# A change to a kernel

A Trainium2 kernel in Tile for eight cores. Each change is traced through the code before it is run; then its result is given, and at the end why.

## The inputs

From the reference program:

~~~python
kernel_name = 'mk_seq_preln_d1_jaxref_r4_b820ba'
~~~

The reference program's inputs, by name, type and shape, before any split over the cores:

~~~text
L0_attn_x: bfloat16 [4, 1024, 256]
L0_attn_wq: bfloat16 [256, 256]
L0_attn_bq: bfloat16 [256]
L0_attn_wk: bfloat16 [256, 256]
L0_attn_bk: bfloat16 [256]
L0_attn_wv: bfloat16 [256, 256]
L0_attn_bv: bfloat16 [256]
L0_attn_wo: bfloat16 [256, 256]
L0_attn_bo: bfloat16 [256]
L0_ffn_wqkv: bfloat16 [2, 256, 1536]
L0_ffn_q_scale: bfloat16 [2, 64]
L0_ffn_k_scale: bfloat16 [2, 64]
L0_ffn_wo: bfloat16 [2, 512, 256]
L0_ffn_ln_g: bfloat16 [2, 256]
L0_ffn_ln_b: bfloat16 [2, 256]
L0_ffn_w1: bfloat16 [2, 256, 1364]
L0_ffn_b1: bfloat16 [2, 1364]
L0_ffn_w2: bfloat16 [2, 682, 256]
L0_ffn_b2: bfloat16 [2, 256]
~~~

## The kernel

This version passes the check below.

~~~python
import numpy as np
import ml_dtypes
import concourse.bass as bass
import concourse.tile as tile
from concourse import mybir
from concourse.libnrt import (
    PhysicalAddress,
    get_dma_mask_from_physical,
    logical_to_physical_core_id,
)
F32 = mybir.dt.float32
BF = mybir.dt.bfloat16
AF = mybir.ActivationFunctionType
OP = mybir.AluOpType
POOL = mybir.EngineType.Pool
GROUPS = [list(range(8))]
HID = 682
C0 = 32
NT = C0 + 640
LN2 = float(np.log(2.0))
def input_shard_spec():
    hb = "hbm"
    return {
        "L0_attn_x": (("core_a", "core_b"), None, None),
        "L0_attn_wq": (None, hb),
        "L0_attn_wk": (None, hb),
        "L0_attn_wv": (None, hb),
        "L0_attn_bq": (hb,),
        "L0_attn_bk": (hb,),
        "L0_attn_bv": (hb,),
    }
def _bf(a):
    return np.ascontiguousarray(a.astype(np.float32)).astype(ml_dtypes.bfloat16)
def _consts():
    p = np.arange(128)
    ident = np.eye(128)
    ones = np.full((128, 128), 1.0 / 256.0)
    blk = (p[:, None] // 32 == np.arange(4)[None, :]).astype(np.float64)
    one_col = np.ones((128, 128))
    key, qry = p[:, None], p[None, :]
    mask = np.concatenate([np.where(key >= qry, 0.0, -1e9), np.where(key <= qry, 0.0, -1e9)], axis=1)
    cap = np.where(key <= qry, 3e38, 0.0)
    fixed = np.concatenate([ident, ones, blk, one_col, mask, cap], axis=1)
    half = np.arange(0, 64, 2, dtype=np.float64)
    inv_freq = 1.0 / 10000.0 ** (half / 64.0)
    t = np.arange(-128, 512, dtype=np.float64)
    ang = inv_freq[:, None] * t[None, :]
    base = (half + 0.4 * 64) / (1.4 * 64)
    sc = base[:, None] ** ((t[None, :] - 192.0) / 64.0)
    tab = np.stack(
        [np.cos(ang) * sc * 8.0, np.sin(ang) * sc * 8.0, np.cos(ang) / sc, np.sin(ang) / sc], axis=1
    )
    tab = np.tile(tab, (4, 1, 1))
    hsel = np.zeros((128, 8))
    hsel[p, p // 16] = 1.0
    hm = np.zeros((8, 128, 1))
    hm[1::2] = 1.0
    return _bf(fixed), _bf(tab), hsel.astype(np.float32), hm.astype(np.float32)
def _peer(arm, rank):
    base = arm.logical - arm.logical % 8
    phys = logical_to_physical_core_id(base + rank, arm.node_id_4, trn_type="TRN2")
    pa = PhysicalAddress.from_phys(phys)
    return pa, get_dma_mask_from_physical(arm.pa.phys, phys)
def kernel(tc, ins, outs):
    nc = tc.nc
    c_fix, c_tab, c_hsel, c_hm = _consts()
    consts = (
        nc.inline_tensor(c_fix, "c_fix"), nc.inline_tensor(c_tab, "c_tab"),
        nc.inline_tensor(c_hsel, "c_hsel"), nc.inline_tensor(c_hm, "c_hm"),
    )
    pid = nc.sync.partition_id()
    par = nc.sync.snap(pid % 2)
    with tc.sbuf_pool(name="guard", bufs=1) as gp:
        bad = _program(tc, ins, outs, consts, pid, par, gp, False)
        again = nc.values_load(bad, min_val=0, max_val=1024)
        with tc.If(again != 0):
            _program(tc, ins, outs, consts, pid, par, gp, True)
def _program(tc, ins, outs, consts, pid, par, gp, safe):
    nc = tc.nc
    V, A, P, T, S = nc.vector, nc.scalar, nc.gpsimd, nc.tensor, nc.sync
    x, out = ins["L0_attn_x"], outs[0]
    d_fix, d_tab, d_hsel, d_hm = consts
    from contextlib import ExitStack
    es = ExitStack()
    cp = es.enter_context(tc.sbuf_pool(name="const", bufs=1))
    wk2 = es.enter_context(tc.sbuf_pool(name="work", bufs=2))
    wk5 = es.enter_context(tc.sbuf_pool(name="work5", bufs=5))
    wk4 = es.enter_context(tc.sbuf_pool(name="work4", bufs=4))
    psS = es.enter_context(tc.psum_pool(name="psS", bufs=2))
    ps3 = es.enter_context(tc.psum_pool(name="ps3", bufs=3))
    psA = es.enter_context(tc.psum_pool(name="psA", bufs=1))
    def pS():
        return psS.tile([128, 2, 512], F32, name="pS")
    def pm(shape=None, dt=F32):
        return ps3.tile(shape or [128, 512], dt, name="pm", tag="m")
    pq = pm
    A.preload_act_table_set("natural_log_exp_and_others")
    inv = None if safe else gp.tile([128, 128], F32, name="inv")
    xt = cp.tile([128, 8, 256], BF, name="xt")
    xv = x[0].rearrange("(w p) d -> p w d", p=128)
    fix = cp.tile([128, 772], BF, name="fix")
    ident, ones, blk, onec = fix[:, 0:128], fix[:, 128:256], fix[:, 256:260], fix[:, 260:388]
    maskt = fix[:, 388:644]
    causal = fix[:, 644:772]
    wa = cp.tile([128, 3, 2, 128], BF, name="wa")
    for j in range(4):
        S.dma_start(out=xt[:, 2 * j : 2 * j + 2, :], in_=xv[:, 2 * j : 2 * j + 2, :])
    A.dma_start(out=fix[:], in_=d_fix[:, :])
    for i, n in enumerate(("wq", "wk", "wv")):
        A.dma_start(out=wa[:, i], in_=ins["L0_attn_" + n][:, :].rearrange("(c p) d -> p c d", p=128))
    vrow = cp.tile([1, 5120], BF, name="vrow", tag="vg")
    voff = {}
    cur = 0
    for n in ("attn_bq", "attn_bk", "attn_bo", "ffn_q_scale", "ffn_k_scale", "ffn_ln_g", "ffn_ln_b", "ffn_b2", "ffn_b1"):
        ap = ins["L0_" + n]
        size = int(np.prod(ap.shape))
        src = ap[:] if len(ap.shape) == 1 else ap[:, :].flatten()
        (P if n in ("attn_bq", "attn_bk") else S).dma_start(out=vrow[0:1, cur : cur + size], in_=src.unsqueeze(0))
        voff[n] = cur
        cur += size
    bvb = cp.tile([128, 128], BF, name="bvb")
    P.dma_start(out=bvb[:], in_=ins["L0_attn_bv"][:].unsqueeze(0).to_broadcast([128, 128]))
    hsel = cp.tile([128, 8], F32, name="hsel")
    P.dma_start(out=hsel[:], in_=d_hsel[:, :])
    hm = cp.tile([128, 1], F32, name="hm")
    S.dma_start(out=hm[:], in_=d_hm[bass.ds(pid, 1), :, :].rearrange("o p f -> (o p) f"))
    xo = cp.tile([128, 5, 256], BF, name="xo")
    S.dma_start(out=xo[:, 0, :], in_=x[0, bass.ds(par * 384, 128), :])
    S.dma_start(
        out=xo[:, 1:5, :], in_=x[0, bass.ds(par * 512, 512), :].rearrange("(w p) d -> p w d", p=128)
    )
    xrow = cp.tile([1, 256], BF, name="xrow")
    S.dma_start(out=xrow[:], in_=x[0, bass.ds(par * 383, 1), :])
    woa = cp.tile([128, 2, 256], BF, name="woa")
    S.dma_start(out=woa[:], in_=ins["L0_attn_wo"][:, :].rearrange("(c p) d -> p c d", p=128))
    wv = cp.tile([128, 2, 2, 512], BF, name="wv")
    wtmp = [cp.tile([128, 2, 1024], BF, name=f"wtmp{l}", tag="wtmp") for l in range(2)]
    wo = cp.tile([128, 2, 4, 256], BF, name="wo")
    w1 = cp.tile([128, 2, 2, 1364], BF, name="w1")
    w2 = cp.tile([128, 2, 6, 256], BF, name="w2")
    tab = cp.tile([128, 4, 640], BF, name="tab")
    S.dma_start(out=tab[:], in_=d_tab[:, :, :])
    for l in range(2):
        wsrc = ins["L0_ffn_wqkv"][l].rearrange("(c p) d -> p c d", p=128)
        if l == 0:
            S.dma_start(out=wtmp[0][:], in_=wsrc[:, :, 0:1024])
        S.dma_start(out=wv[:, l], in_=wsrc[:, :, 1024:1536])
        S.dma_start(out=w1[:, l], in_=ins["L0_ffn_w1"][l].rearrange("(c p) d -> p c d", p=128))
        S.dma_start(out=wo[:, l], in_=ins["L0_ffn_wo"][l].rearrange("(c p) d -> p c d", p=128))
        S.dma_start(
            out=w2[:, l, 0:5], in_=ins["L0_ffn_w2"][l, 0:640, :].rearrange("(c p) d -> p c d", p=128)
        )
        S.dma_start(out=w2[0:42, l, 5], in_=ins["L0_ffn_w2"][l, 640:682, :])
    def col(dst, off, width=128, start=True, stop=True):
        T.matmul(dst, lhsT=vrow[0:1, off : off + width], rhs=onec[0:1, 0:1], start=start, stop=stop)
    ca = cp.tile([128, 4], F32, name="ca")
    pc = pm([128, 4])
    col(pc[:, 0:1], voff["attn_bq"])
    col(pc[:, 1:2], voff["attn_bk"])
    col(pc[:, 2:3], voff["attn_bo"])
    col(pc[:, 3:4], voff["attn_bo"] + 128)
    V.tensor_scalar(out=ca[:, 0:1], in0=pc[:, 0:1], scalar1=0.25, scalar2=None, op0=OP.mult)
    V.tensor_copy(out=ca[:, 1:4], in_=pc[:, 1:4])
    eps = cp.tile([128, 1], F32, name="eps")
    V.memset(eps[:], 1e-5)
    rb = cp.tile([128, 1], F32, name="rb")
    V.memset(rb[:], 8.0 * LN2)
    mhalf = cp.tile([128, 1], F32, name="mhalf")
    V.memset(mhalf[:], -0.5)
    va = cp.tile([128, 8, 8, 17], BF, name="va")
    P.memset(va[:], 1.0)
    zt = cp.tile([128, 2, 1024], BF, name="zt")
    kT = cp.tile([128, 1024], BF, name="kT")
    qv = cp.tile([128, 8, 1024], BF, name="qv", tag="qv")
    def prologue(b):
        for j in (2 * b, 2 * b + 1):
            mv = wk2.tile([128, 2, 2], F32, name="mv")
            for i in range(2):
                st = wk2.tile([128, 6], F32, name="st")
                V.bn_stats(out=st[:], in_=xt[:, 2 * j + i, :])
                V.bn_aggr(out=mv[:, i, :], in_=st[:])
            rs = wk2.tile([128, 2], F32, name="rs")
            A.activation(out=rs[:], in_=mv[:, :, 1], func=AF.Ln, bias=eps[:])
            A.activation(out=rs[:], in_=rs[:], func=AF.Exp, scale=-0.5)
            zp = pm([128, 2, 256], BF)
            for i in range(2):
                z = wk2.tile([128, 256], BF, name="z")
                V.tensor_scalar(
                    out=z[:], in0=xt[:, 2 * j + i, :], scalar1=mv[:, i, 0:1], scalar2=rs[:, i : i + 1],
                    op0=OP.subtract, op1=OP.mult,
                )
                for c in range(2):
                    T.transpose(
                        out=zp[:, c, i * 128 : i * 128 + 128], in_=z[:, c * 128 : c * 128 + 128], identity=ident
                    )
            A.copy(out=zt[:, :, j * 256 : j * 256 + 256], in_=zp[:])
        sl = slice(b * 512, b * 512 + 512)
        pk = pq()
        for c in range(2):
            T.matmul(pk[:], lhsT=wa[:, 1, c, :], rhs=zt[:, c, sl], start=c == 0, stop=c == 1)
        A.activation(out=kT[:, sl], in_=pk[:], func=AF.Identity, bias=ca[:, 1:2])
        pqq = pq()
        for c in range(2):
            T.matmul(pqq[:], lhsT=wa[:, 0, c, :], rhs=zt[:, c, sl], start=c == 0, stop=c == 1)
        qt = wk2.tile([128, 512], BF, name="qt")
        A.activation(out=qt[:], in_=pqq[:], func=AF.Identity, bias=ca[:, 0:1], scale=0.25)
        for v in range(8):
            V.tensor_scalar(
                out=qv[:, v, b * 512 + 256 : b * 512 + 512], in0=qt[:, 256:512], scalar1=hsel[:, v : v + 1],
                scalar2=None, op0=OP.mult,
            )
        for v in range(8):
            P.tensor_scalar(
                out=qv[:, v, b * 512 : b * 512 + 256], in0=qt[:, 0:256], scalar1=hsel[:, v : v + 1], scalar2=1.0,
                op0=OP.mult, op1=OP.mult,
            )
        pv = pm([128, 4, 128])
        for i in range(4):
            w = b * 4 + i
            for c in range(2):
                T.matmul(
                    pv[:, i, :], lhsT=zt[:, c, w * 128 : w * 128 + 128], rhs=wa[:, 2, c, :], start=c == 0, stop=c == 1
                )
        V.tensor_tensor(
            out=va[:, b * 4 : b * 4 + 4, :, 0:16],
            in0=pv[:].rearrange("p w (h d) -> p w h d", d=16),
            in1=bvb[:].rearrange("p (h d) -> p h d", d=16).unsqueeze(1).to_broadcast([128, 4, 8, 16]),
            op=OP.add,
        )
    ot_own = cp.tile([128, 1024], BF, name="ot_own")
    acc = {}
    def stir(ap, n, rhs=None):
        for _ in range(n):
            T.matmul(ap, lhsT=ident, rhs=fix[:, 0 : ap.shape[-1]] if rhs is None else rhs, start=True, stop=True, skip_group_check=True)
    def warm(n):
        t = pS()
        for i in range(n):
            stir(t[:, i % 2, :], 1)
    def max_a(qi):
        mx = wk2.tile([128, 8], F32, name="mx")
        n = 128 * qi + 128
        for h in range(8):
            s = pS()
            q = qv[:, h, qi * 128 : qi * 128 + 128]
            flat = s[:].rearrange("p j m -> p (j m)")
            for k0 in range(0, n, 512):
                k1 = min(n, k0 + 512)
                T.matmul(flat[:, k0:k1], lhsT=q, rhs=kT[:, k0:k1], start=True, stop=True)
            T.matmul(flat[:, n - 128 : n], lhsT=maskt[:, 128:256], rhs=ident, start=False, stop=True, skip_group_check=True)
            V.tensor_reduce(out=mx[:, h : h + 1], in_=flat[:, 0:n], axis=mybir.AxisListType.X, op=OP.max)
            V.tensor_scalar(
                out=hn[0][:, h // 4, 128 * (h % 4) : 128 * (h % 4) + 128], in0=ident,
                scalar1=mx[:, h : h + 1], scalar2=-1.0, op0=OP.mult, op1=OP.mult,
            )
    def scores_a(qi, kb):
        if safe and kb == qi:
            max_a(qi)
        s = pS()
        for j in range(2):
            T.matmul(
                s[:, j, :].rearrange("p (v q) -> p v q", v=4), lhsT=kT[:, kb * 128 : kb * 128 + 128],
                rhs=qv[:, 4 * j : 4 * j + 4, qi * 128 : qi * 128 + 128], start=True, stop=not safe,
            )
            if safe:
                if qi == kb:
                    T.matmul(
                        s[:, j, :].rearrange("p (v q) -> p v q", v=4), lhsT=ident,
                        rhs=maskt[:, 128:256].unsqueeze(1).to_broadcast([128, 4, 128]), start=False, stop=False,
                    )
                T.matmul(s[:, j, :], lhsT=onec, rhs=hn[0][:, j, 0:512], start=False, stop=True)
        pe = wk4.tile([128, 8, 128], BF, name="pe", tag="pex")
        A.activation(out=pe[:], in_=s[:].rearrange("p j (v q) -> p (j v) q", v=4), func=AF.Exp)
        if qi == kb:
            V.tensor_tensor(out=pe[:], in0=pe[:], in1=causal.unsqueeze(1).to_broadcast([128, 8, 128]), op=OP.min)
        return pe
    def values_a(pe, qi, kb):
        if qi not in acc:
            acc[qi] = (psA.tile([128, 8, 17], F32, name="pa", tag="pa"), [0])
        po, count = acc[qi]
        for h in range(8):
            T.matmul(
                po[:, h, :], lhsT=pe[:, h, :], rhs=va[:, kb, h, :], start=count[0] == 0, stop=count[0] >= 8 * qi,
                skip_group_check=True,
            )
            count[0] += 1
        if count[0] == 8 * (qi + 1):
            finish_a(qi, po)
            del acc[qi]
    def finish_a(qi, po):
        rc = wk2.tile([128, 8], F32, name="rc")[:] if safe else inv[:, 8 * qi : 8 * qi + 8]
        V.reciprocal(out=rc, in_=po[:, :, 16])
        on = wk2.tile([128, 8, 16], BF, name="on")
        V.tensor_tensor(
            out=on[:], in0=po[:, :, 0:16], in1=rc.unsqueeze(2).to_broadcast([128, 8, 16]), op=OP.mult
        )
        op_ = pq([128, 128], BF)
        T.transpose(out=op_[:], in_=on[:].rearrange("p h d -> p (h d)"), identity=ident)
        V.tensor_copy(out=ot_own[:, qi * 128 : qi * 128 + 128], in_=op_[:])
    ot_own = cp.tile([128, 1024], BF, name="ot_own")
    pending = []
    blocks = [(qi, kb) for qi in (3, 2, 0, 4, 1, 5, 6, 7) for kb in [qi] + list(range(qi))]
    def attend_a(n, flush=False):
        for _ in range(n):
            qi, kb = blocks.pop(0)
            pending.append((scores_a(qi, kb), qi, kb))
            if len(pending) > 2:
                values_a(*pending.pop(0))
        while flush and pending:
            values_a(*pending.pop(0))
    ot = cp.tile([128, 2, NT], BF, name="ot")
    P.memset(ot[:, :, 0 : C0 + 128], 0.0)
    def exchange_a(w):
        here = slice(C0 + 128 * w, C0 + 128 * w + 128)
        shared = [ot[:, :, here]]
        if w == 1:
            shared.append(ot[:, :, 0 : C0 + 128])
        with tc.collective(replica_groups=GROUPS, shared_outs=shared, sems=1, alternate_barrier_sems=True) as cc:
            (sem,) = cc.sems
            for arm in tc.SwitchCoreId([POOL]):
                r = arm.logical % 8
                h = r % 2
                def parts(dst):
                    g = w - 1 + 4 * (dst % 2)
                    out_ = [(here, slice(128 * g, 128 * g + 128))]
                    if w == 1 and dst % 2:
                        out_.append((slice(0, C0 + 128), slice(384 - C0, 512)))
                    return out_
                n = 0
                for dst in (r ^ 1, r):
                    pa, mask = _peer(arm, dst)
                    for d, s_ in parts(dst):
                        cc.remote_dma(
                            ot[:, h, d], ot_own[:, s_], remote_sem=sem, pid=pa.pnc, routing_id=pa.rid,
                            dma_engine_mask=mask,
                        )
                    n += _peer_mask(arm, dst, r) * len(parts(r))
                cc.wait_inc(sem, n, acquire=shared)
    lc = []
    rot = cp.tile([128, 2, 2, 2, 2, 640], BF, name="rot", tag="big")
    qsx = cp.tile([1, 2, 2, 2, 4, 32], BF, name="qsx")
    wp = cp.tile([128, 2, 2, 4, 2, 4, 32], BF, name="wp")
    def layer_constants(l):
        if l == 0:
            for i, n in enumerate(("ffn_q_scale", "ffn_k_scale")):
                P.tensor_copy(
                    out=qsx[:, i].rearrange("p l a h d -> p (l a) h d"),
                    in_=vrow[0:1, voff[n] : voff[n] + 128].rearrange("p (g d) -> p g d", d=32)
                    .unsqueeze(2).to_broadcast([1, 4, 4, 32]),
                )
        for c in range(2):
            for ab in range(2):
                V.tensor_copy(
                    out=wp[:, l, c, :, ab],
                    in_=wtmp[l][:, c, :].rearrange("p (g h a d) -> p g h a d", g=4, h=4, a=2)[:, :, :, ab, :],
                )
        if l == 0:
            S.dma_start(
                out=wtmp[1][:], in_=ins["L0_ffn_wqkv"][1].rearrange("(c p) d -> p c d", p=128)[:, :, 0:1024]
            )
        pc = pm([128, 10])
        for i, n in enumerate(("ffn_q_scale", "ffn_k_scale")):
            for ab in range(2):
                T.matmul(
                    pc[:, 2 * i + ab : 2 * i + ab + 1],
                    lhsT=qsx[0:1, i, l, ab].rearrange("p h d -> p (h d)"),
                    rhs=onec[0:1, 0:1], start=True, stop=True,
                )
        for i, n in enumerate(("ffn_ln_g", "ffn_ln_b", "ffn_b2")):
            for c in range(2):
                col(pc[:, 4 + 2 * i + c : 5 + 2 * i + c], voff[n] + l * 256 + c * 128)
        cl = cp.tile([128, 10], F32, name=f"cl{l}")
        V.tensor_copy(out=cl[:], in_=pc[:])
        pb = pm([128, 12])
        for i in range(12):
            o = (i // 6) * HID + (i % 6) * 128
            w = 128 if i % 6 < 5 else 42
            col(pb[0:w, i : i + 1], voff["ffn_b1"] + l * 1364 + o, w)
        b1 = cp.tile([128, 12], F32, name=f"b1{l}")
        for g in range(2):
            V.tensor_copy(out=b1[:, 6 * g : 6 * g + 5], in_=pb[:, 6 * g : 6 * g + 5])
            V.tensor_copy(out=b1[0:42, 6 * g + 5 : 6 * g + 6], in_=pb[0:42, 6 * g + 5 : 6 * g + 6])
        tcs, tss = rot[:, l, 0], rot[:, l, 1]
        for k in range(2):
            for ab in range(2):
                V.tensor_scalar(
                    out=tcs[:, ab, k, :], in0=tab[:, 2 * k, :], scalar1=cl[:, 2 * k + ab : 2 * k + ab + 1], scalar2=None,
                    op0=OP.mult,
                )
                V.tensor_scalar(
                    out=tss[:, ab, k, :], in0=tab[:, 2 * k + 1, :], scalar1=cl[:, 2 * k + 1 - ab : 2 * k + 2 - ab],
                    scalar2=-1.0 if ab == 0 else 1.0, op0=OP.mult, op1=OP.mult,
                )
        lc.append((cl, b1, tcs, tss))
    x1 = cp.tile([128, 2, NT], BF, name="x1")
    u0 = cp.tile([128, 2, NT], BF, name="u0", tag="u")
    def lnorm(*args):
        for _ in lnorm_steps(*args):
            pass
    def lnorm_steps(src, dst, n, runs=1):
        cut = (lambda t: t.rearrange("p (r m) -> p r m", r=runs)) if runs > 1 else (lambda t: t)
        size = "S" if n < 130 else "L"
        room = 129 if n < 130 else 258
        pmn = pm([128, n])
        for c in range(2):
            T.matmul(cut(pmn[:]), lhsT=ones, rhs=src[c], start=c == 0, stop=c == 1)
        yield
        xc = wk2.tile([128, 2, room], BF, name="xc", tag="xc" + size)[:, :, 0:n]
        for c in range(2):
            V.tensor_tensor(out=cut(xc[:, c, :]), in0=src[c], in1=cut(pmn[:]), op=OP.subtract)
        sq = wk2.tile([128, 2, room], BF, name="lsq", tag="lsq" + size)[:, :, 0:n]
        V.tensor_tensor(out=sq, in0=xc, in1=xc, op=OP.mult)
        yield
        cols = [(o, 128) for o in range(n % 128, n, 128)]
        if n % 128:
            cols.append((0, n % 128))
        pvr = pm([128, len(cols)])
        for i, (o, _) in enumerate(cols):
            for c in range(2):
                T.matmul(pvr[:, i : i + 1], lhsT=sq[:, c, o : o + 128], rhs=ones[:, 0:1], start=c == 0, stop=c == 1)
        var = wk2.tile([128, 3], F32, name="var")[:, 0 : len(cols)]
        V.tensor_scalar(out=var, in0=pvr[:], scalar1=1e-5, scalar2=None, op0=OP.add)
        rstd = wk2.tile([128, 3], BF, name="rstd")[:, 0 : len(cols)]
        P.tensor_tensor(out=rstd, in0=var, in1=mhalf[:].to_broadcast([128, len(cols)]), op=OP.pow)
        yield
        prs = pm([128, n])
        for i, (o, m) in enumerate(cols):
            T.matmul(
                prs[:, o : o + m], lhsT=rstd[:, i : i + 1].to_broadcast([128, 128]), rhs=ident[:, 0:m], start=True, stop=True
            )
        yield
        V.tensor_tensor(out=dst, in0=xc, in1=prs[:].unsqueeze(1).to_broadcast([128, 2, n]), op=OP.mult)
    def join_a(w):
        t0, n = (C0 - 1, 129) if w == 0 else (C0 + 128 * w, 128)
        py = pq([128, 2, n])
        for c in range(2):
            for k in range(2):
                T.matmul(
                    py[:, c, :], lhsT=woa[:, k, c * 128 : c * 128 + 128], rhs=ot[:, k, t0 : t0 + n],
                    start=k == 0, stop=False,
                )
            if w == 0:
                T.matmul(py[:, c, 0:1], lhsT=xrow[0:1, c * 128 : c * 128 + 128], rhs=onec[0:1, 0:1], start=False, stop=False)
                T.matmul(py[:, c, 1:129], lhsT=xo[:, 0, c * 128 : c * 128 + 128], rhs=ident, start=False, stop=True)
            else:
                T.matmul(py[:, c, :], lhsT=xo[:, w, c * 128 : c * 128 + 128], rhs=ident, start=False, stop=True)
            V.tensor_scalar(
                out=x1[:, c, t0 : t0 + n], in0=py[:, c, :], scalar1=ca[:, 2 + c : 3 + c], scalar2=None, op0=OP.add
            )
        lnorm([x1[:, c, t0 : t0 + n] for c in range(2)], u0[:, :, t0 : t0 + n], n)
        if w == 0:
            V.tensor_scalar(
                out=u0[:, :, t0 : t0 + n], in0=u0[:, :, t0 : t0 + n], scalar1=hm[:], scalar2=None, op0=OP.mult
            )
    vb = []
    for i in range(5):
        t = cp.tile([128, 8, 65], BF, name=f"vb{i}")
        P.memset(t[:, :, 64:65], 1.0)
        if i == 0:
            P.tensor_scalar(out=t[:, :, 64], in0=t[:, :, 64], scalar1=hm[:], scalar2=1.0, op0=OP.mult, op1=OP.mult)
        vb.append(t)
    xout = cp.tile([128, 4, 256], BF, name="xout")
    def sh(u, t0, n):
        return [u[:, 0, t0 : t0 + n], u[:, 1, t0 - 1 : t0 - 1 + n]]
    def pair_send(pairs):
        with tc.collective(
            replica_groups=GROUPS, shared_outs=[d for d, _ in pairs], sems=1, alternate_barrier_sems=True
        ) as cc:
            (sem,) = cc.sems
            for arm in tc.SwitchCoreId([POOL]):
                r = arm.logical % 8
                pa, mask = _peer(arm, r ^ 1)
                n = 0
                for d, s_ in pairs:
                    cc.remote_dma(d, s_, remote_sem=sem, pid=pa.pnc, routing_id=pa.rid, dma_engine_mask=mask)
                    n += _peer_mask(arm, r ^ 1, r)
                cc.wait_inc(sem, n, acquire=[d for d, _ in pairs])
    kr = [None] * 5
    uns = [cp.tile([128, 2, NT], BF, name=f"ua{l}") for l in range(2)]
    st = {}
    def proj1(l, u, w, pool=False):
        k0 = 1 if w == 0 else 0
        h = sh(u, C0 + 128 * w, 128)
        qs_sb = wk5.tile([128, 2, 2, 2, 128], BF, name="qs_sb")
        for k in range(k0, 2):
            pt = pm([128, 2, 2, 128])
            for ab in range(2):
                for hg in range(2):
                    for c in range(2):
                        lt = wp[:, l, c, 2 * k + hg, ab].rearrange("p h d -> p (h d)")
                        T.matmul(pt[:, ab, hg, :], lhsT=lt, rhs=h[c], start=c == 0, stop=c == 1)
            A.copy(out=qs_sb[:, :, k], in_=pt[:])
        ks = slice(k0, 2)
        sq = wk2.tile([128, 2, 2, 2, 128], BF, name="sq")
        V.tensor_tensor(out=sq[:, :, ks], in0=qs_sb[:, :, ks], in1=qs_sb[:, :, ks], op=OP.mult)
        cl, b1, tcs, tss = lc[l]
        t1 = wk2.tile([128, 2, 2, 2, 128], BF, name="t1")
        t2 = wk2.tile([128, 2, 2, 2, 128], BF, name="t2")
        ts_ = slice(128 * w, 128 * w + 128)
        nk = 2 - k0
        for ab in range(2):
            (P if pool else V).tensor_tensor(
                out=t2[:, ab, ks], in0=qs_sb[:, 1 - ab, ks],
                in1=tss[:, ab, ks, ts_].unsqueeze(2).to_broadcast([128, nk, 2, 128]), op=OP.mult,
            )
        for ab in range(2):
            V.tensor_tensor(
                out=t1[:, ab, ks], in0=qs_sb[:, ab, ks],
                in1=tcs[:, ab, ks, ts_].unsqueeze(2).to_broadcast([128, nk, 2, 128]), op=OP.mult,
            )
        st[w] = (k0, ks, t1, t2, sq)
    def proj2(l, w, warmers=0, newton=False):
        k0, ks, t1, t2, sq = st[w]
        bank = pm()
        stir(bank[:], warmers)
        pss = bank[:, 0:16].rearrange("p (k g h) -> p k g h", k=2, g=2)
        for k in range(k0, 2):
            for hg in range(2):
                for ab in range(2):
                    T.matmul(pss[:, k, hg, :], lhsT=sq[:, ab, k, hg, :], rhs=blk, start=ab == 0, stop=ab == 1)
        rr = wk2.tile([128, 2, 2, 4], F32, name="rr")
        V.tensor_scalar(out=rr[:, ks], in0=pss[:, ks], scalar1=1e-24, scalar2=None, op0=OP.max)
        rbf = wk2.tile([128, 2, 2, 4, 32], BF, name="rbf")
        wide = rbf[:, ks].rearrange("p k g h d -> p (k g h) d")
        n = 8 * (2 - k0)
        x_ = rr[:, ks].rearrange("p k g h -> p (k g h)")
        if newton:
            y = wk2.tile([128, 2, 8], F32, name="ry")[:, ks].rearrange("p k h -> p (k h)")
            t = wk2.tile([128, 2, 8], F32, name="rt")[:, ks].rearrange("p k h -> p (k h)")
            yi, xi = y.bitcast(mybir.dt.int32), x_.bitcast(mybir.dt.int32)
            V.tensor_scalar(out=yi, in0=xi, scalar1=1, scalar2=None, op0=OP.logical_shift_right)
            V.tensor_scalar(out=yi, in0=yi, scalar1=-1, scalar2=0x5F3759DF, op0=OP.mult, op1=OP.add)
            for _ in range(2):
                V.tensor_tensor(out=t, in0=y, in1=y, op=OP.mult)
                V.scalar_tensor_tensor(out=t, in0=t, scalar=-0.5, in1=x_, op0=OP.mult, op1=OP.mult)
                V.scalar_tensor_tensor(out=y, in0=t, scalar=1.5, in1=y, op0=OP.add, op1=OP.mult)
            A.copy(out=wide, in_=y.unsqueeze(2).to_broadcast([128, n, 32]))
        else:
            A.activation(out=x_, in_=x_, func=AF.Ln, scale=65536.0)
            A.activation(out=wide, in_=x_.unsqueeze(2).to_broadcast([128, n, 32]), func=AF.Exp, scale=-0.5, bias=rb[:])
        st[w] = (k0, ks, t1, t2, rbf)
    def proj3(l, w):
        k0, ks, t1, t2, rbf = st[w]
        prb = pm([128, 2, 2, 128], BF)
        for k in range(k0, 2):
            for hg in range(2):
                T.transpose(out=prb[:, k, hg, :], in_=rbf[:, k, hg].rearrange("p h d -> p (h d)"), identity=ident)
        V.tensor_tensor(out=t1[:, :, ks], in0=t1[:, :, ks], in1=t2[:, :, ks], op=OP.add)
        qr = wk5.tile([128, 2, 2, 2, 128], BF, name="qr")
        for ab in range(2):
            V.tensor_tensor(out=qr[:, ab, ks], in0=t1[:, ab, ks], in1=prb[:, ks], op=OP.mult)
        kr[w] = qr
    def projv(l, u, w):
        h = sh(u, C0 + 128 * w, 128)
        pvv = pm()
        for c in range(2):
            T.matmul(pvv[:], lhsT=h[c], rhs=wv[:, l, c, :], start=c == 0, stop=c == 1)
        A.copy(out=vb[w][:, :, 0:64], in_=pvv[:].rearrange("p (h d) -> p h d", d=64))
    def absent(t):
        T.matmul(
            t.rearrange("p (g m) -> p g m", g=2)[:, :, 0:128], lhsT=onec,
            rhs=nohalo[:].unsqueeze(1).to_broadcast([128, 2, 128]), start=False, stop=False, skip_group_check=True,
        )
    def max_b(l, w):
        qr = kr[w]
        sc = [pS(), pS()]
        for g in range(2):
            for b in range(2):
                for ab in range(2):
                    for hp in range(4):
                        rows = slice(32 * hp, 32 * hp + 32)
                        T.matmul(
                            sc[hp // 2][:, hp % 2, 256 * g + 128 * b : 256 * g + 128 * b + 128],
                            lhsT=qr[rows, ab, 0, g, :], rhs=kr[w - 1 + b][rows, ab, 1, g, :],
                            start=ab == 0 and b == 0 and g == 0, stop=False,
                            tile_position=(32 * hp, 0), skip_group_check=True,
                        )
        mx = wk2.tile([128, 4, 2], F32, name="mxb")
        for hh in range(2):
            for j in range(2):
                rows = sc[hh][:, j, :].rearrange("p (g m) -> p g m", g=2)
                if w == 1:
                    absent(sc[hh][:, j, :])
                for b in range(2):
                    T.matmul(
                        rows[:, :, 128 * b : 128 * b + 128], lhsT=maskt[:, 128 * b : 128 * b + 128],
                        rhs=ident.unsqueeze(1).to_broadcast([128, 2, 128]), start=False, stop=b == 1, skip_group_check=True,
                    )
                V.tensor_reduce(out=mx[:, 2 * hh + j, :], in_=rows, axis=mybir.AxisListType.X, op=OP.max)
        for i in range(8):
            V.tensor_scalar(
                out=hn[l][:, i // 4, 128 * (i % 4) : 128 * (i % 4) + 128], in0=ident,
                scalar1=mx[:, i // 2, i % 2 : i % 2 + 1], scalar2=-1.0, op0=OP.mult, op1=OP.mult,
            )
    if safe:
        nohalo = cp.tile([128, 128], BF, name="nohalo")
        V.tensor_scalar(out=nohalo[:], in0=onec, scalar1=hm[:], scalar2=-1.0, op0=OP.mult, op1=OP.add)
        V.tensor_scalar(out=nohalo[:], in0=nohalo[:], scalar1=1e9 / 128, scalar2=None, op0=OP.mult)
    def att1(w, warmers=0, pool=False, l=0):
        if safe:
            pool = False
            max_b(l, w)
        qr = kr[w]
        sc = [pS(), pS()]
        for t in sc:
            for j in range(warmers):
                stir(t[:, j, :], 1)
        for g in range(2):
            for b in range(2):
                for ab in range(2):
                    for hp in range(4):
                        rows = slice(32 * hp, 32 * hp + 32)
                        T.matmul(
                            sc[hp // 2][:, hp % 2, 256 * g + 128 * b : 256 * g + 128 * b + 128],
                            lhsT=kr[w - 1 + b][rows, ab, 1, g, :], rhs=qr[rows, ab, 0, g, :],
                            start=ab == 0 and b == 0 and g == 0, stop=pool and ab == 1 and b == 0,
                            tile_position=(32 * hp, 0), skip_group_check=True,
                        )
        pexs = []
        for hh in range(2):
            for j in range(2):
                for g in range(2):
                    if pool and g == 1:
                        continue
                    rows = sc[hh][:, j, :].rearrange("p (g m) -> p g m", g=2)
                    if pool:
                        T.matmul(
                            rows[:, :, 128:256], lhsT=ident, rhs=maskt[:, 128:256].unsqueeze(1).to_broadcast([128, 2, 128]),
                            start=False, stop=True, skip_group_check=True,
                        )
                    elif g == 0:
                        T.matmul(
                            rows, lhsT=ident, rhs=maskt.unsqueeze(1).to_broadcast([128, 2, 256]),
                            start=False, stop=True, skip_group_check=True,
                        )
                if safe:
                    if w == 1:
                        absent(sc[hh][:, j, :])
                    T.matmul(
                        sc[hh][:, j, :].rearrange("p (g b m) -> p g b m", g=2, b=2), lhsT=onec,
                        rhs=hn[l][:, hh, 256 * j : 256 * j + 256].rearrange("p (g m) -> p g m", g=2).unsqueeze(2).to_broadcast([128, 2, 2, 128]),
                        start=False, stop=True, skip_group_check=True,
                    )
            pex = wk4.tile([128, 2, 2, 2, 128], BF, name="pex")
            A.activation(out=pex[:].rearrange("p j g b i -> p j (g b i)"), in_=sc[hh][:], func=AF.Exp)
            if pool:
                far = pex[:].rearrange("p j g b i -> p (j g) b i")[:, :, 0, :]
                P.affine_select(
                    out=far, in_=far, pattern=[[0, 4], [-1, 128]], compare_op=OP.is_ge, fill=0.0, base=0,
                    channel_multiplier=1,
                )
            pexs.append(pex)
        st["p", w] = pexs
    def att2(w, warmers=0, l=0):
        pexs = st["p", w]
        on = wk2.tile([128, 8, 64], BF, name="onb")
        for g in range(2):
            bank = pm()
            stir(bank[:, 0:260], warmers)
            po = bank[:, 0:260].rearrange("p (h d) -> p h d", h=4)
            for hp in range(4):
                for b in range(2):
                    T.matmul(
                        po[:, hp, :], lhsT=pexs[hp // 2][:, hp % 2, g, b, :], rhs=vb[w - 1 + b][:, 4 * g + hp, :],
                        start=b == 0, stop=b == 1,
                    )
            slot = 64 + 32 * l + 8 * (w - 1) + 4 * g
            rc = wk2.tile([128, 4], F32, name="rcb")[:] if safe else inv[:, slot : slot + 4]
            V.reciprocal(out=rc, in_=po[:, :, 64])
            V.tensor_tensor(
                out=on[:, 4 * g : 4 * g + 4, :], in0=po[:, :, 0:64],
                in1=rc.unsqueeze(2).to_broadcast([128, 4, 64]), op=OP.mult,
            )
        st["o", w] = on
    def att3(l, u, w):
        for _ in att3_steps(l, u, w):
            pass
    def att3_steps(l, u, w):
        un = uns[l]
        t0 = C0 + 128 * w
        onf = st["o", w][:].rearrange("p h d -> p (h d)")
        pot = pq([128, 4, 128], BF)
        for c in range(4):
            T.transpose(out=pot[:, c, :], in_=onf[:, c * 128 : c * 128 + 128], identity=ident)
        oT = wk2.tile([128, 4, 128], BF, name="oT")
        A.copy(out=oT[:], in_=pot[:])
        yield
        bank = pm([128, 256])
        py = bank[:].rearrange("p (c t) -> p c t", c=2)
        for c in range(2):
            for k in range(4):
                T.matmul(
                    py[:, c, :], lhsT=wo[:, l, k, c * 128 : c * 128 + 128], rhs=oT[:, k, :], start=k == 0, stop=k == 3
                )
        V.tensor_tensor(out=un[:, :, t0 : t0 + 128], in0=py[:], in1=u[:, :, t0 : t0 + 128], op=OP.add)
    def send_shift(l):
        rx = cp.tile([128, 32], BF, name=f"rx{l}")
        pair_send([(rx[:], uns[l][:, 1, NT - 32 : NT])])
        V.tensor_scalar(
            out=uns[l][:, 1, C0 + 127 : C0 + 128], in0=rx[:, 31:32], scalar1=hm[:], scalar2=None, op0=OP.mult
        )
    hn = [cp.tile([128, 2, 514], BF, name=f"hn{l}", tag="hn") for l in range(2)]
    gt = [None, None]
    u2 = cp.tile([128, 2, NT], BF, name="u2", tag="u")
    b2row = cp.tile([1, 256], BF, name="b2row")
    P.dma_start(out=b2row[:], in_=ins["L0_ffn_b2"][1:2, :])
    def keep(n):
        if "first" not in st:
            st["first"] = pS()
        stir(st["first"][:, 0, 0:256], n)
    def fill(n, rhs):
        stir(psA.tile([128, 512], F32, name="pf", tag="pa")[:, 0 : rhs.shape[-1]], n, rhs)
    CH = [[(0, 258, 126), (258, 256, None)], [(0, 256, 256), (258, 256, 0)]]
    def ffn_norm(l, k):
        for _ in ffn_norm_steps(l, k):
            pass
    def ffn_norm_steps(l, k):
        un, (col0, n, tok) = uns[l], CH[l][k]
        if tok is None:
            src = [
                un[:, c, C0 + 128 - c : C0 + 640 - c].rearrange("p (r m) -> p r m", m=128)[:, 0:4:3, :] for c in range(2)
            ]
        else:
            src = [un[:, c, C0 + 128 + tok - c : C0 + 128 + tok - c + n] for c in range(2)]
        dst = hn[l][:, :, col0 : col0 + n]
        yield from lnorm_steps(src, dst, n, 2 if tok is None else 1)
        for c in range(2):
            V.tensor_scalar(
                out=dst[:, c, :], in0=dst[:, c, :], scalar1=lc[l][0][:, 4 + c : 5 + c],
                scalar2=lc[l][0][:, 6 + c : 7 + c], op0=OP.mult, op1=OP.add,
            )
    def ffn_gate(l, k):
        for i in range(6):
            gate_mm(l, k, i)
            gate_mul(l, k, i)
    def gate_mm(l, k, i, warmers=0):
        cl, b1, _, _ = lc[l]
        col0, m, _ = CH[l][k]
        if gt[l] is None:
            gt[l] = cp.tile([128, 6, 514], BF, name=f"gt{l}", tag="vg")
        n = 128 if i < 5 else 42
        if i == 0 and "first" in st:
            t = st.pop("first")
            banks = [t[:, g, :] for g in range(2)]
        elif i % 3 < 2:
            t = pS()
            banks = [t[:, g, :] for g in range(2)]
        else:
            banks = [psA.tile([128, 512], F32, name="pg", tag="pa")[:]]
            if m > 256:
                banks.append(pm()[:])
        half = [banks[0][0:n, m * g : m * g + m] if m <= 256 else banks[g][0:n, 0:m] for g in range(2)]
        stir(banks[0][:, 0:256], warmers)
        for g in (1, 0):
            o = g * HID + i * 128
            for c in range(2):
                T.matmul(
                    half[g], lhsT=w1[:, l, c, o : o + n], rhs=hn[l][:, c, col0 : col0 + m],
                    start=c == 0, stop=c == 1, skip_group_check=True,
                )
        ge = wk2.tile([128, 258], BF, name="ge")
        A.activation(out=ge[0:n, 0:m], in_=half[1], func=AF.Gelu, bias=b1[0:n, 6 + i : 7 + i])
        st["g", l, k, i] = (half[0], ge)
    def gate_mul(l, k, i):
        half, ge = st["g", l, k, i]
        col0, m, _ = CH[l][k]
        n = 128 if i < 5 else 42
        V.scalar_tensor_tensor(
            out=gt[l][0:n, i, col0 : col0 + m], in0=half, scalar=lc[l][1][0:n, i : i + 1],
            in1=ge[0:n, 0:m], op0=OP.add, op1=OP.mult,
        )
    def ffn_out0(k):
        col0, m, tok = CH[0][k]
        runs = [(0, m, tok)] if k == 0 else [(128, 128, 384), (0, 126, 0)]
        for c in range(2):
            py = pq([128, m])
            for i in range(6):
                n = 128 if i < 5 else 42
                T.matmul(
                    py[:], lhsT=w2[0:n, 0, i, c * 128 : c * 128 + 128], rhs=gt[0][0:n, i, col0 : col0 + m],
                    start=i == 0, stop=i == 5,
                )
            for p, n, t in runs:
                loc = slice(C0 + 128 + t, C0 + 128 + t + n)
                V.scalar_tensor_tensor(
                    out=u2[:, c, loc], in0=py[:, p : p + n], scalar=lc[0][0][:, 8 + c : 9 + c],
                    in1=uns[0][:, c, loc], op0=OP.add, op1=OP.add,
                )
    def ffn_out1(w):
        out1_start(w)
        out1_rest(w)
    def out1_start(w):
        py = pq([128, 256])
        tok = slice(C0 + 128 + w * 128, C0 + 256 + w * 128)
        T.matmul(py[:], lhsT=onec[0:1, :], rhs=b2row[:], start=True, stop=False)
        for c in range(2):
            for t in (x1, uns[1]):
                T.matmul(
                    py[:, c * 128 : c * 128 + 128], lhsT=t[:, c, tok], rhs=ident, start=False, stop=False,
                    skip_group_check=True,
                )
        st["y", w] = py
    def out1_rest(w):
        py = st["y", w]
        col0 = (0, 128)[w % 2] + (258, 0)[w // 2]
        for i in range(6):
            n = 128 if i < 5 else 42
            T.matmul(
                py[:], lhsT=gt[1][0:n, i, col0 : col0 + 128], rhs=w2[0:n, 1, i, :], start=False, stop=i == 5,
            )
    def store(w, engine):
        if engine is A:
            A.copy(out=xout[:, w, :], in_=st["y", w][:])
        else:
            V.tensor_copy(out=xout[:, w, :], in_=st["y", w][:])
    ov = out[:, :, :].rearrange("b (h w p) d -> p (b h) w d", h=2, p=128)
    def finish(order, queues):
        with tc.collective(
            replica_groups=GROUPS, shared_outs=[gath[:, :, w] for w in order], sems=2, alternate_barrier_sems=True
        ) as cc:
            for arm in tc.SwitchCoreId([POOL]):
                r = arm.logical % 8
                pa, mask = _peer(arm, 0)
                for w, sem in zip(order, cc.sems):
                    cc.remote_dma(
                        gath[:, r, w], xout[:, w], remote_sem=sem, pid=pa.pnc, routing_id=pa.rid, dma_engine_mask=mask
                    )
                if r == 0:
                    for w, sem in zip(order, cc.sems):
                        cc.wait_inc(sem, sum(_peer_mask(arm, q, 0) for q in range(8)), acquire=[gath[:, :, w]])
        for i, w in enumerate(order):
            queues[i].dma_start(out=ov[:, :, w], in_=gath[:, :, w])
    def check_sums():
        lim = gp.tile([128, 4], F32, name="lim")
        mine = gp.tile([128, 2], BF, name="mine")
        every = gp.tile([128, 8, 2], BF, name="every")
        V.tensor_reduce(out=lim[:, 0:1], in_=inv[:], axis=mybir.AxisListType.X, op=OP.max)
        V.tensor_reduce(out=lim[:, 1:2], in_=inv[:], axis=mybir.AxisListType.X, op=OP.min)
        V.tensor_scalar(out=lim[:, 2:3], in0=lim[:, 0:1], scalar1=1e25, scalar2=None, op0=OP.is_le)
        V.tensor_scalar(out=lim[:, 3:4], in0=lim[:, 1:2], scalar1=1e-30, scalar2=None, op0=OP.is_ge)
        V.tensor_tensor(
            out=mine[:], in0=lim[:, 2:3].to_broadcast([128, 2]), in1=lim[:, 3:4].to_broadcast([128, 2]), op=OP.mult
        )
        with tc.collective(replica_groups=GROUPS, shared_outs=[every[:]], sems=1, alternate_barrier_sems=True) as cc:
            (sem,) = cc.sems
            cc.remote_dma_broadcast_einops(every[:], mine[:], remote_sem=sem, repeat="R p f -> S p R f")
            cc.wait_inc(sem, 16, acquire=[every[:]])
        return every
    def count_bad(every):
        pf = pm([128, 16])
        T.matmul(pf[:], lhsT=onec, rhs=every[:].rearrange("p r f -> p (r f)"), start=True, stop=True)
        tot = gp.tile([1, 2], F32, name="tot")
        V.tensor_reduce(out=tot[:, 0:1], in_=pf[0:1, 0:16:2], axis=mybir.AxisListType.X, op=OP.add)
        bad = gp.tile([1, 1], mybir.dt.int32, name="bad")
        V.tensor_scalar(out=bad[:], in0=tot[:, 0:1], scalar1=-1.0, scalar2=1024.0, op0=OP.mult, op1=OP.add)
        return bad[0:1, 0:1]
    if safe:
        prologue(0)
        prologue(1)
        layer_constants(0)
        layer_constants(1)
        attend_a(36, flush=True)
        for w in range(1, 5):
            exchange_a(w)
        for l, u in ((0, u0), (1, u2)):
            for w in range(5):
                if l == 0:
                    join_a(w)
                proj1(l, u, w)
                proj2(l, w)
                projv(l, u, w)
                proj3(l, w)
                if w:
                    att1(w, l=l)
                    att2(w, l=l)
                    att3(l, u, w)
            send_shift(l)
            if l == 0:
                for k in range(2):
                    ffn_norm(0, k)
                    ffn_gate(0, k)
                    ffn_out0(k)
                rh = cp.tile([128, 2, 160], BF, name="rh")
                pair_send([(rh[:, c, :], u2[:, c, NT - 160 : NT]) for c in range(2)])
                V.tensor_scalar(out=u2[:, :, 0 : C0 + 128], in0=rh[:], scalar1=hm[:], scalar2=None, op0=OP.mult)
        gath = cp.tile([128, 8, 4, 256], BF, name="gath", tag="big")
        for w in range(4):
            S.dma_start(out=gath[:, :, w], in_=xv)
        for k in range(2):
            ffn_norm(1, k)
            ffn_gate(1, k)
        for w in (3, 2, 1, 0):
            ffn_out1(w)
            store(w, A)
        finish((3, 2), (S, S))
        finish((1, 0), (S, A))
        es.close()
        return None
    manual = lambda: tc.manual_schedule(engines={mybir.EngineType.Activation})
    prologue(0)
    warm(10)
    attend_a(4)
    prologue(1)
    attend_a(3)
    layer_constants(0)
    attend_a(6, flush=True)
    exchange_a(1)
    join_a(0)
    join_a(1)
    attend_a(5)
    proj1(0, u0, 0)
    proj1(0, u0, 1)
    attend_a(3, flush=True)
    exchange_a(2)
    layer_constants(1)
    proj2(0, 0)
    projv(0, u0, 0)
    proj2(0, 1)
    proj3(0, 0)
    projv(0, u0, 1)
    join_a(2)
    attend_a(3)
    proj3(0, 1)
    proj1(0, u0, 2)
    attend_a(4, flush=True)
    exchange_a(3)
    join_a(3)
    proj2(0, 2)
    projv(0, u0, 2)
    attend_a(3)
    proj3(0, 2)
    proj1(0, u0, 3)
    att1(1)
    attend_a(3)
    att2(1)
    proj2(0, 3)
    projv(0, u0, 3)
    attend_a(2, flush=True)
    exchange_a(4)
    att1(2, 0, True)
    proj3(0, 3)
    att3(0, u0, 1)
    join_a(4)
    att2(2)
    proj1(0, u0, 4)
    att1(3, 0, True)
    proj2(0, 4, 1)
    att3(0, u0, 2)
    projv(0, u0, 4)
    att2(3)
    proj3(0, 4)
    att3(0, u0, 3)
    att1(4, 0, True)
    tick = cp.tile([1, 1], BF, name="tick")
    EN = mybir.EngineType
    ordered = lambda: tc.manual_schedule(engines={EN.Activation, EN.PE, EN.DVE})
    with ordered():
        A.activation(out=tick[:], in_=st["p", 4][1][0:1, 1, 1, 1, 127:128], func=AF.Gelu)
        ffn_norm(0, 0)
        att2(4)
        a3, nb = att3_steps(0, u0, 4), ffn_norm_steps(0, 1)
        gate_mm(0, 0, 0)
        next(a3)
        gate_mm(0, 0, 1)
        gate_mul(0, 0, 0)
        next(a3, 0)
        gate_mul(0, 0, 1)
        gate_mm(0, 0, 2)
        gate_mm(0, 0, 3)
        gate_mul(0, 0, 2)
        gate_mul(0, 0, 3)
        send_shift(0)
        next(nb)
        gate_mm(0, 0, 4)
        gate_mm(0, 0, 5)
        next(nb)
        gate_mul(0, 0, 4)
        gate_mul(0, 0, 5)
        next(nb)
        ffn_out0(0)
        next(nb)
        next(nb, 0)
        proj1(1, u2, 2, True)
        gate_mm(0, 1, 0)
        gate_mm(0, 1, 1)
        gate_mul(0, 1, 0)
        gate_mul(0, 1, 1)
        gate_mm(0, 1, 2)
        gate_mm(0, 1, 3)
        gate_mul(0, 1, 2)
        gate_mul(0, 1, 3)
        gate_mm(0, 1, 4)
        gate_mm(0, 1, 5)
        gate_mul(0, 1, 4)
        gate_mul(0, 1, 5)
        proj1(1, u2, 3, True)
        ffn_out0(1)
        proj2(1, 2, 0, True)
        proj2(1, 3, 0, True)
        A.preload_act_table_set("natural_log_exp_and_others")
    rh = cp.tile([128, 2, 160], BF, name="rh")
    pair_send([(rh[:, c, :], u2[:, c, NT - 160 : NT]) for c in range(2)])
    proj1(1, u2, 4, True)
    proj3(1, 2)
    proj3(1, 3)
    V.tensor_scalar(out=u2[:, :, 0 : C0 + 128], in0=rh[:], scalar1=hm[:], scalar2=None, op0=OP.mult)
    proj1(1, u2, 1, True)
    proj2(1, 4)
    projv(1, u2, 2)
    projv(1, u2, 3)
    att1(3, 0, True, l=1)
    proj2(1, 1)
    proj3(1, 4)
    projv(1, u2, 4)
    proj1(1, u2, 0, True)
    att2(3, l=1)
    att1(4, 0, True, l=1)
    proj3(1, 1)
    proj2(1, 0)
    projv(1, u2, 1)
    att3(1, u2, 3)
    att2(4, l=1)
    att1(2, 0, True, l=1)
    proj3(1, 0)
    projv(1, u2, 0)
    att3(1, u2, 4)
    send_shift(1)
    att2(2, l=1)
    att1(1, 0, True, l=1)
    att3(1, u2, 2)
    gath = cp.tile([128, 8, 4, 256], BF, name="gath", tag="big")
    V.tensor_copy(out=gath[:, 0, :, 0], in_=uns[1][:, 1, C0 + 127 : C0 + 128].to_broadcast([128, 4]))
    for w in (3, 2, 1, 0):
        S.dma_start(out=gath[:, :, w], in_=xv)
    with ordered():
        A.activation(out=tick[:], in_=st["p", 1][1][0:1, 1, 1, 1, 127:128], func=AF.Gelu)
        a3, na, nb = att3_steps(1, u2, 1), ffn_norm_steps(1, 0), ffn_norm_steps(1, 1)
        keep(4)
        att2(1, l=1)
        next(na)
        keep(1)
        next(a3)
        keep(3)
        next(na)
        next(na)
        every = check_sums()
        next(a3, 0)
        keep(4)
        next(nb)
        next(na)
        keep(6)
        next(na, 0)
        next(nb)
        gate_mm(1, 0, 0)
        gate_mm(1, 0, 1)
        next(nb)
        gate_mm(1, 0, 2)
        gate_mul(1, 0, 0)
        gate_mul(1, 0, 1)
        next(nb)
        next(nb, 0)
        gate_mm(1, 0, 3)
        gate_mul(1, 0, 2)
        gate_mm(1, 0, 4)
        gate_mul(1, 0, 3)
        gate_mm(1, 0, 5)
        gate_mul(1, 0, 4)
        out1_start(3)
        out1_start(2)
        gate_mm(1, 1, 0)
        gate_mul(1, 0, 5)
        gate_mm(1, 1, 1)
        gate_mul(1, 1, 0)
        gate_mm(1, 1, 2)
        gate_mul(1, 1, 1)
        out1_rest(3)
        gate_mm(1, 1, 3)
        gate_mul(1, 1, 2)
        store(3, A)
        out1_rest(2)
        out1_start(1)
        gate_mm(1, 1, 4)
        gate_mul(1, 1, 3)
        store(2, A)
        out1_start(0)
        gate_mm(1, 1, 5)
        gate_mul(1, 1, 4)
        gate_mul(1, 1, 5)
        out1_rest(1)
        store(1, A)
        out1_rest(0)
        store(0, V)
        bad = count_bad(every)
    finish((3, 2), (S, S))
    finish((1, 0), (S, A))
    es.close()
    return bad
def _peer_mask(arm, src, dst):
    base = arm.logical - arm.logical % 8
    ps = logical_to_physical_core_id(base + src, arm.node_id_4, trn_type="TRN2")
    pd = logical_to_physical_core_id(base + dst, arm.node_id_4, trn_type="TRN2")
    return bin(get_dma_mask_from_physical(ps, pd)).count("1")
~~~

## The check

Each version is built for the chip and then run in the instruction-level simulator with its race detector on. The run must end, and the outputs must be finite and agree with the reference within bounds. A version can fail by a data race, a semaphore race, a deadlock, NaN or inf, wrong values, a read of memory that it has not written, or a refusal by the build. The simulator fills memory that was never written with NaN and refuses most reads of bytes that still belong to an earlier tile. Tile gives a tile its slot at its first write; tiles of one tag take their slots in the order in which the code first writes them, while other ready work may be reordered; a deadlock over slots is found when the kernel is built.

## Change 1, to the kernel above

~~~diff
--- before.py
+++ after.py
@@ -84,6 +84,7 @@
     es = ExitStack()
     cp = es.enter_context(tc.sbuf_pool(name="const", bufs=1))
     wk2 = es.enter_context(tc.sbuf_pool(name="work", bufs=2))
+    wk3 = es.enter_context(tc.sbuf_pool(name="work3", bufs=3))
     wk5 = es.enter_context(tc.sbuf_pool(name="work5", bufs=5))
     wk4 = es.enter_context(tc.sbuf_pool(name="work4", bufs=4))
     psS = es.enter_context(tc.psum_pool(name="psS", bufs=2))
@@ -493,8 +494,8 @@
         sq = wk2.tile([128, 2, 2, 2, 128], BF, name="sq")
         V.tensor_tensor(out=sq[:, :, ks], in0=qs_sb[:, :, ks], in1=qs_sb[:, :, ks], op=OP.mult)
         cl, b1, tcs, tss = lc[l]
-        t1 = wk2.tile([128, 2, 2, 2, 128], BF, name="t1")
-        t2 = wk2.tile([128, 2, 2, 2, 128], BF, name="t2")
+        t1 = wk3.tile([128, 2, 2, 2, 128], BF, name="t1")
+        t2 = wk3.tile([128, 2, 2, 2, 128], BF, name="t2")
         ts_ = slice(128 * w, 128 * w + 128)
         nk = 2 - k0
         for ab in range(2):
@@ -968,13 +969,13 @@
         gate_mm(0, 0, 3)
         gate_mul(0, 0, 2)
         gate_mul(0, 0, 3)
+        gate_mm(0, 0, 4)
+        gate_mm(0, 0, 5)
+        gate_mul(0, 0, 4)
+        gate_mul(0, 0, 5)
         send_shift(0)
         next(nb)
-        gate_mm(0, 0, 4)
-        gate_mm(0, 0, 5)
         next(nb)
-        gate_mul(0, 0, 4)
-        gate_mul(0, 0, 5)
         next(nb)
         ffn_out0(0)
         next(nb)
@@ -999,34 +1000,35 @@
         A.preload_act_table_set("natural_log_exp_and_others")
     rh = cp.tile([128, 2, 160], BF, name="rh")
     pair_send([(rh[:, c, :], u2[:, c, NT - 160 : NT]) for c in range(2)])
-    proj1(1, u2, 4, True)
-    proj3(1, 2)
-    proj3(1, 3)
-    V.tensor_scalar(out=u2[:, :, 0 : C0 + 128], in0=rh[:], scalar1=hm[:], scalar2=None, op0=OP.mult)
-    proj1(1, u2, 1, True)
-    proj2(1, 4)
-    projv(1, u2, 2)
-    projv(1, u2, 3)
-    att1(3, 0, True, l=1)
-    proj2(1, 1)
-    proj3(1, 4)
-    projv(1, u2, 4)
-    proj1(1, u2, 0, True)
-    att2(3, l=1)
-    att1(4, 0, True, l=1)
-    proj3(1, 1)
-    proj2(1, 0)
-    projv(1, u2, 1)
-    att3(1, u2, 3)
-    att2(4, l=1)
-    att1(2, 0, True, l=1)
-    proj3(1, 0)
-    projv(1, u2, 0)
-    att3(1, u2, 4)
-    send_shift(1)
-    att2(2, l=1)
-    att1(1, 0, True, l=1)
-    att3(1, u2, 2)
+    with ordered():
+        proj1(1, u2, 4, True)
+        proj3(1, 2)
+        proj3(1, 3)
+        projv(1, u2, 2)
+        projv(1, u2, 3)
+        proj2(1, 4)
+        att1(3, 0, True, l=1)
+        proj3(1, 4)
+        projv(1, u2, 4)
+        V.tensor_scalar(out=u2[:, :, 0 : C0 + 128], in0=rh[:], scalar1=hm[:], scalar2=None, op0=OP.mult)
+        proj1(1, u2, 1, True)
+        att1(4, 0, True, l=1)
+        att2(3, l=1)
+        proj2(1, 1)
+        proj1(1, u2, 0, True)
+        att3(1, u2, 3)
+        att2(4, l=1)
+        proj3(1, 1)
+        proj2(1, 0)
+        projv(1, u2, 1)
+        att1(2, 0, True, l=1)
+        proj3(1, 0)
+        att3(1, u2, 4)
+        send_shift(1)
+        projv(1, u2, 0)
+        att1(1, 0, True, l=1)
+        att2(2, l=1)
+        att3(1, u2, 2)
     gath = cp.tile([128, 8, 4, 256], BF, name="gath", tag="big")
     V.tensor_copy(out=gath[:, 0, :, 0], in_=uns[1][:, 1, C0 + 127 : C0 + 128].to_broadcast([128, 4]))
     for w in (3, 2, 1, 0):
~~~

### Trace

1. The diff, in order.
 - Hunk 1 adds SBUF pool `wk3`, `bufs=3`.
 - Hunk 2 moves tags `t1` and `t2` (bf16 [128,2,2,2,128], 2048 B per partition) from `wk2` to `wk3`: one more slot each.
 - Hunk 3, in the first `ordered()` block, moves `gate_mm`/`gate_mul(0, 0, 4)` and `(0, 0, 5)` ahead of `send_shift(0)` and `next(nb)`. It touches `pS`, `pa`, `m` and `ge`.
 - Hunk 4 puts the layer-1 projection and attention section under `ordered()` and permutes it. It touches `m`, `pS`, `pex`, `qs_sb`, `qr`, `sq`, `rbf`, `onb`, `vb[w]`, `u2`, `uns[1]` and the collective of `send_shift(1)`.

2. Space. Growth is 2 × 2048 = 4096 B. `const` adds to about 138,300 B (the largest: `big` 20,480, `qv` 16,384, `w1` 10,912, `vg` 10,240, `wp` 8192). `work` without t1/t2 is about 22,100, `work5` 20,480, `work4` 8192, `guard` about 700, and `work3` is now 12,288. The total is about 202,100 B. The Trainium skill gives about 208 KiB usable, 212,992 B, so some 10 KiB stay free. The safe build opens its pools after `es.close()` and adds only `nohalo`, `mx` and `mxb`. Space holds.

3. Hunk 3: does gate 4 or 5 need a slot still held? New serial order: mm2, mm3, mul2, mul3, mm4, mm5, mul4, mul5. `ge` has two slots: mm2 and mm3 fill them, mul2 and mul3 read them, then mm4 and mm5 take them. `pS`: i=0, 1, 3, 4 use it; mm4 takes the slot of mm1, read by mul1. `pa`: mm2 then mm5, with mul2 between. As m = 258, mm2 and mm5 also take a `pm` bank, read by the Gelu at once. Nothing is left held.

4. Do the moved gates read what is not written yet? They read `hn[0]` columns 0..257, from `ffn_norm(0, 0)`, which stays at the head of the block. `next(nb)` reads `un[:, c, C0 + 128 - c : ...]`, whose c=1 run begins at column C0+127; `send_shift(0)` writes that and still precedes the first `next(nb)`. `ffn_out0(0)` reads gates 0 to 5, all multiplied by then. Consecutive `next(nb)` calls hold at most one `pm` tile and one `xcL`/`lsqL` pair. Sound.

5. Hunk 4, slots along program order. With PE, ACT and DVE held to this order, a cycle would need a tile whose slot's previous holder is read only later in the order.
 - `t1`/`t2`: w=2 and w=3 come from the first ordered block, w=4 takes the third slot. `proj3(1, 2)` and `proj3(1, 3)` free two, `proj3(1, 4)` the third, all before `proj1(1, u2, 1, True)`. `proj1(1, u2, 0, True)` takes another. With two slots, `proj1(1, u2, 4, True)` ahead of `proj3(1, 2)` would have been stuck; three close it.
 - `rbf` (2): w=2, w=3 are held; proj3 of both precedes `proj2(1, 4)`. Then proj3(4) precedes proj2(1), and proj3(1) precedes proj2(0).
 - `sq` (2): w=4 is consumed by `proj2(1, 4)`; w=1 by `proj2(1, 1)` before w=0 is written. Never more than two are live.
 - `qr` (5): layer 1 writes w=2,3,4,1,0 over layer-0 tiles 0..4, whose last reader, `att1(4, 0, True)`, lies before the first ordered block. `qs_sb` (5) likewise.

6. `pex` has four slots and each `att1` takes two. att1(3) makes 2, att1(4) makes 4, att2(3) and att2(4) release all; att1(2) makes 2, att1(1) makes 4, att2(2) releases two, and w=1 waits for the last block, where `tick` and `att2(1, l=1)` read it. The layer-0 pair for w=4 was read by `att2(4)` in the first ordered block. Four are reached twice, never five.

7. PSUM. Each `att1` takes both `pS` slots and ends with an Exp of each, so the next finds both released. `m` (3): each of proj1, proj2, proj3, projv, att2 and att3 reads its tile in its own body; none leaves one open here. `onb` (2): att2(3), att3(3), att2(4), att3(4), att2(2), att3(2): one at a time. No slot cycle.

8. Data order: is each operand written before its reader?
 - att1(3) needs `kr[2]`, `kr[3]`: proj3(2), proj3(3) come before. att1(4) needs `kr[4]`: proj3(4) comes before. att1(2) needs `kr[1]`: proj3(1) comes before. att1(1) needs `kr[0]`: proj3(0) comes before. A stale layer-0 entry would have been the danger; none is taken.
 - att2(3) needs `vb[2]`, `vb[3]`: the two early projv. att2(4) needs `vb[4]`: projv(4). att2(2) needs `vb[1]`: projv(1). att2(1) needs `vb[0]`: projv(0), ahead of the last block.
 - `u2` for w=2,3,4 is tokens 127..511, from both `ffn_out0` calls. w=1 reads column C0+127 and w=0 columns C0-1 on; the `V.tensor_scalar` from `rh` fills 0..159 and precedes both.

9. Could `send_shift(1)`, now inside `ordered()`, hang? It sends `uns[1][:, 1, NT - 32 : NT]`, written by `att3(1, u2, 4)` just before it. The DVE multiply into C0+127 waits for the peer's DMA; the peer sends from its own att3(4), which needs nothing later on its queues. On Pool, the `t2` multiplies and `affine_select` that att3(4) depends on are producers of the collective's source, so they cannot fall behind its wait. `affine_select` for att1(1) may sit after it, but nothing before the collective needs that one. The collectives keep their sequence: `pair_send`, `send_shift(1)`, `check_sums`, so barrier semaphores alternate in that sequence too.

10. Remaining writes. `gath` takes the `big` slot of `rot`; its last readers are the t1 and t2 multiplies of `proj1(1, u2, 0, True)`, earlier in the code, and Tile makes the release wait on all accessors, Pool's included. ACT functions in the new block are Ln, Exp and copies, under the set preloaded at the end of the previous block; Gelu returns only in the last. No operand or engine is new: Pool still touches only SBUF (`qs_sb`, `tss`, `pex`).

11. Weighing. No fault was met. The riskiest new access is `proj1(1, u2, 4, True)` writing `t1`/`t2` while w=2 and w=3 are held under fixed order; `wk3` with `bufs=3` closes it. Next is the four-deep `pex`, closed by att2(3) and att2(4) standing before att1(2). What remains open is only how the builder orders Pool work beside the fixed queues. The forecast is a pass.

Verdict before the run: it passes the check (chance of passing: 86 in 100).

### Result

The version passed the check.

## Why change 1 passed

A near version deadlocked:

~~~text
concourse.bass_interp.DeadlockException: Deadlock detected!
Tile t2_11301 (needed by I-11302, InstTensorTensor from kernel.py::501) is waiting for a slot of tag 't2' (without tag= or offset=, a tile's tag is its name) of pool 'work' (bufs=2); all of that tag's slots are held by t2_9587, t2_9664.
Tile t1_11300 (needed by I-11304, InstTensorTensor from kernel.py::506) is waiting for a slot of tag 't1' (without tag= or offset=, a tile's tag is its name) of pool 'work' (bufs=2); all of that tag's slots are held by t1_9586, t1_9663.
If the tiles on a line above must be live at the same time, raise bufs= for their tag or give some of them another tag.
[cut]
~~~

From that version to this one:

~~~diff
--- before.py
+++ after.py
@@ -85,4 +85,5 @@
     cp = es.enter_context(tc.sbuf_pool(name="const", bufs=1))
     wk2 = es.enter_context(tc.sbuf_pool(name="work", bufs=2))
+    wk3 = es.enter_context(tc.sbuf_pool(name="work3", bufs=3))
     wk5 = es.enter_context(tc.sbuf_pool(name="work5", bufs=5))
     wk4 = es.enter_context(tc.sbuf_pool(name="work4", bufs=4))
@@ -494,6 +495,6 @@
         V.tensor_tensor(out=sq[:, :, ks], in0=qs_sb[:, :, ks], in1=qs_sb[:, :, ks], op=OP.mult)
         cl, b1, tcs, tss = lc[l]
-        t1 = wk2.tile([128, 2, 2, 2, 128], BF, name="t1")
-        t2 = wk2.tile([128, 2, 2, 2, 128], BF, name="t2")
+        t1 = wk3.tile([128, 2, 2, 2, 128], BF, name="t1")
+        t2 = wk3.tile([128, 2, 2, 2, 128], BF, name="t2")
         ts_ = slice(128 * w, 128 * w + 128)
         nk = 2 - k0
~~~

The place most likely to break is the third live pair of rotary tiles. Inside the first `ordered()` block `proj1(1, u2, 2, True)` and `proj1(1, u2, 3, True)` each write a `t1` and a `t2`, and neither is released before `proj3`: `t2` is last read in `V.tensor_tensor(out=t1[:, :, ks], in0=t1[:, :, ks], in1=t2[:, :, ks], op=OP.add)`, and `t1` in the multiplies into `qr` that follow it. The new block puts `proj1(1, u2, 4, True)` before `proj3(1, 2)` and fixes the order of the vector queue, so a third `t1` must exist before the first is freed.

The near version kept both tags in `work` (bufs=2). Its message shows `t2_11301` and `t1_11300` waiting while both slots of each tag are held by two earlier tiles. The message names no windows; that the waiters are window 4 and the holders windows 2 and 3 is likely, from the order of the code. The lines that differ, `wk3 = es.enter_context(tc.sbuf_pool(name="work3", bufs=3))` and the two `wk3.tile` calls, supply the missing slot. In the earlier passing kernel `proj1(1, u2, 4, True)` also came before `proj3(1, 2)`, but outside `ordered()`, so the ready `proj3` work could be taken first.

The rule, that a tile waits for a slot of its tag, comes from the message.

The trace in hindsight. The forecast was right. Step 5 decided it: three pairs are live when `proj1(1, u2, 4, True)` runs, and `bufs=3` covers them; it also said that two slots "would have been stuck", which the near version's run shows.

One step holds a false detail and one a loose one; neither changes the forecast. Step 2 says that the safe build adds only `nohalo`, `mx` and `mxb`; it also takes `rc` and `rcb` from `wk2`, which the fast build replaces by slices of `inv`, a few tens of bytes per slot. Step 9 speaks of Pool work falling behind the collective's wait, which is loose if it means `cc.wait_inc`. `cc.wait_inc(sem, n, acquire=[d for d, _ in pairs])` only declares the count: it executes nothing and holds no engine, and on the receiving core later accesses of `rx`, here the multiply into column C0+127, wait for it.

The doubt left in step 11, how Pool work is ordered beside the fixed queues, is settled for the build and simulator only; no run on a chip is shown.

To carry over. When a section is put under a fixed engine order, count for each tag, at each first write, the tiles still held, those from before the section included, whose last reader stands behind that write in its engine's order, and compare the count, the new tile included, with `bufs`.
